# A change to a kernel

A Trainium2 kernel in raw Bass. Each change is traced through the code before it is run; then its result is given, and at the end why.

## The inputs

From the reference program:

~~~python
kernel_name = 'mk_metaformer_d1_conv_nchw256_r2_ce81ca'
~~~

The reference program's inputs, by name, type and shape:

~~~text
x: float32 [4, 128, 32, 32]
L0_conv_offset_w: float32 [27, 128, 3, 3]
L0_conv_offset_b: float32 [27]
L0_conv_dcn_w: float32 [128, 128, 3, 3]
L0_ffn_W_gat: float32 [128, 16]
L0_ffn_att_src: float32 [4, 4]
L0_ffn_att_dst: float32 [4, 4]
L0_ffn_b_gat: float32 [16]
L0_ffn_ln_gamma: float32 [16]
L0_ffn_ln_beta: float32 [16]
L0_ffn_W1: float32 [4, 128, 256]
L0_ffn_b1: float32 [4, 256]
L0_ffn_W2: float32 [4, 256, 128]
L0_ffn_b2: float32 [4, 128]
L0_ffn_edge_index: int32 [2, 524288]
~~~

## The kernel

This version passes the check below. Parts that the changes do not touch are left out, as marked.

~~~python
from contextlib import ExitStack
import concourse.bass as bass
from concourse import mybir
P = 128
ALU = mybir.AluOpType
ACT = mybir.ActivationFunctionType
AX = mybir.AxisListType
F32 = mybir.dt.float32
BF16 = mybir.dt.bfloat16
I32 = mybir.dt.int32
RMAX = bass.bass_isa.ReduceOp.max
class Steps:
    def __init__(self, sem):
        self.sem, self.base, self.n = sem, 0, 0
# ... lines 15 to 19 left out
def metaformer(nc, x, offw, offb, dcnw, wgat, att_s, att_d, b_gat, ln_g, ln_b, w1, b1, w2, b2, edges, out,
               general_always=False):
    B, C, H, W = x.shape
    HW = H * W
    M = B * HW
    NT = M // P
    TB = HW // P
    K = 9
    NOFF = 3 * K
    HEADS, NE = att_s.shape
# ... lines 30 to 35 left out
    NSEG = EC // SEG
    CAP = 56
    PCAP = 16
    PICKED = 104
    OWN = 56
    REST = 96
    SUB = 10
    NSUB = NT // 4
    PC = SUB * NSUB
    ROW = HEADS + HEADS * (NE + 1)
    VAL = HEADS * (NE + 1)
    LO = 64
    assert PC == OWN + REST // 4 and EC % SEG == 0 and NSEG * 2 == NT and M == LO * LO and NE == 4
    with ExitStack() as ctx:
        def sb(name, shape, dt=F32):
            return ctx.enter_context(nc.sbuf_tensor(name, shape, dt))
        def sem(name):
            return ctx.enter_context(nc.semaphore(name))
# ... lines 54 to 57 left out
        lo_rows = nc.dram_tensor("lo_rows", [PC, P], BF16)
# ... lines 59 to 66 left out
        def late(shape):
# ... lines 68 to 71 left out
            assert late_at[0] <= B * PH * PW
# ... lines 73 to 80 left out
        assert CELLS == 2 * YI
# ... lines 82 to 89 left out
        NSC, NST = 6912, 2 * K * C
        scratch = sb("scratch", [P, NSC])
        samp = scratch[:, NSC - NST:].rearrange("p (u k c) -> p u k c", u=2, k=K)
        ident = sb("ident", [P, P])
# ... lines 94 to 105 left out
        PARTS = 2
        CODES = PARTS * P
        GROUPS = NT // PARTS
# ... lines 109 to 111 left out
        edge_ring = scratch[:, 2048:2048 + RING * 2 * SEG].bitcast(I32).rearrange("p (r s e) -> p r s e", r=RING, s=2)
# ... lines 113 to 119 left out
        dve_gate = sb("dve_gate", [P, 64])
# ... lines 121 to 131 left out
        pairs1 = sb("pairs1", [P, NSEG * PCAP])
        pairs2 = sb("pairs2", [P, PICKED + 8])
        lost = sb("lost", [P, 2])
        pk_i = sb("pk_i", [P, 6, PC], I32)
        pk_src = sb("pk_src", [P, PC], I32)
        pk_row = sb("pk_row", [P, PC])
        pk_lo = sb("pk_lo", [P, PC], BF16)
        pk_lo_f = sb("pk_lo_f", [P, OWN])
        lo_digits = sb("lo_digits", [P // 2, P], BF16)
        pk_code = sb("pk_code", [P, PC])
        pk_hi = sb("pk_hi", [P, PC])
        pk_group = sb("pk_group", [P, PC])
        pk_void = sb("pk_void", [P, PC])
        pk_bound = sb("pk_bound", [P, 2, PC])
        pk_out = sb("pk_out", [P, 2, PC])
# ... lines 147 to 169 left out
        val = scratch[:, PAIRS:PAIRS + 2 * SUB * VAL].rearrange("p (u c v) -> p u c v", u=2, v=VAL)
        hi_hot = scratch[:, PAIRS + 2 * SUB * VAL:PAIRS + 2 * SUB * (VAL + NT)].rearrange("p (u c i) -> p u c i", u=2, i=NT)
        assert VAL + NT <= P // 2
        NR = 10
        code_hot = arena[:, AFTER:AFTER + NR * CODES].rearrange("p (r l) -> p r l", r=NR)
        assert SUB % NR == 0
        SPREAD = PAIRS + 2 * SUB * (VAL + NT)
        spread = scratch[:, SPREAD:SPREAD + NR * GROUPS * VAL].rearrange("p (r i v) -> p r i v", r=NR, i=GROUPS)
        GROUP = SPREAD + NR * GROUPS * VAL
        group_hot = scratch[:, GROUP:GROUP + 2 * SUB * GROUPS].rearrange("p (u c i) -> p u c i", u=2, i=GROUPS)
        assert GROUP + 2 * SUB * GROUPS <= 6656
        hid = scratch[:, 0:2048].rearrange("p (f t) -> p f t", f=4)
        wins_flat = scratch[:, PAIRS:PAIRS + NT * NE * NE]
        lost_to = scratch[:, PAIRS + NT * NE * NE:PAIRS + NT * NE * (NE + 2)].rearrange("p (n i e) -> p n i e", n=2, i=NT)
# ... lines 184 to 188 left out
        cmp = scratch[:, 6656:6912].rearrange("p (n i) -> p n i", n=8)
# ... lines 190 to 193 left out
        g_lohi = sb("g_lohi", [P, 2, GC])
        beta_mean = sb("beta_mean", [P, NE])
        act_gate = sb("act_gate", [P, 4])
        off_sb = arena[:, 0:NT * NOFF].rearrange("p (t c) -> p t c", c=NOFF)
        TK = NT * K
        OROWS = 8
        NCH = H // OROWS
        col_sums = scratch[:, NSC - 2 * OROWS * W - NOFF:NSC - NOFF].rearrange("p (u f) -> p u f", u=2)
        add_taps = scratch[:, NSC - NOFF:NSC]
        (py, px, cy, cx, hy0, hy1, hx0, hx1, mask) = (
            arena[:, NT * NOFF + n * TK:NT * NOFF + (n + 1) * TK].rearrange("p (t k) -> p t k", k=K) for n in range(9))
        (cy_i, cx_i, by_i, bx_i) = (
            arena[:, NT * NOFF + (9 + n) * TK:NT * NOFF + (10 + n) * TK].bitcast(I32).rearrange("p (t k) -> p t k", k=K)
            for n in range(4))
        at = AFTER + NR * CODES
# ... lines 209 to 216 stand in the diff
        UNITS = NE * NSUB
# ... lines 218 to 224 stand in the diff
            bounds = []
            for k, z in ((c0 + BLOCK, 4.5), (c0 + 1, -4.5)):
                rank = k * (1.0 - 1.0 / (9.0 * k) + z / (3.0 * k ** 0.5)) ** 3
                bounds.append(min(max(int((1.0 - rank / 64.0) * GROUPS), 0), GROUPS - 1))
            return bounds[0], bounds[1] + 1
        def step_window(s):
            bounds = [window(c) for c in range(s * SUB, (s + 1) * SUB)]
# ... lines 232 to 237 stand in the diff
        w_in, offw_in = sem("w_in"), sem("offw_in")
        ident_ready, ring_ready, pad_ready, add_ready = (sem(n) for n in ("ident_ready", "ring_ready", "pad_ready",
                                                                          "add_ready"))
        cols_done, cols_copied = sem("cols_done"), sem("cols_copied")
        e_in = [sem(f"e_in{r}") for r in range(RING)]
        pool_step = sem("pool_step")
        x_turned, x_copied = sem("x_turned"), sem("x_copied")
        var_ready, root_done = sem("var_ready"), sem("root_done")
        general_known = sem("general_known")
        g_rows_in = [[sem(f"general_{n}_in{u}") for n in ("src", "dst")] for u in range(2)]
        (g_step, g_free, g_edges_in, g_idx, g_lg, g_ex, g_spread, g_used, g_sums, g_gate) = (
            sem("general_" + n) for n in ("step", "free", "edges_in", "idx", "lg", "ex", "spread", "used", "sums",
                                          "gate"))
        normed, n_turned, n_copied = sem("normed"), sem("n_turned"), sem("n_copied")
        cells_out = [sem(f"cells_out{b}") for b in range(B)]
        off_done, off_read, mask_done = sem("off_done"), sem("off_read"), sem("mask_done")
        dve = sem("dve")
        sampled = sem("sampled")
        cells_in = [sem(f"cells_in{s}") for s in range(6)]
        scaled_a, scaled_v, turned, samp_ready, conv_done, conv_read = (
            sem(n) for n in ("scaled_a", "scaled_v", "turned", "samp_ready", "conv_done", "conv_read"))
        hot_ready, hist_done = sem("hot_ready"), sem("hist_done")
        hist_copied, hist_read = sem("hist_copied"), sem("hist_read")
        t_normed, t_turned, t_copied = sem("t_normed"), sem("t_turned"), sem("t_copied")
        shift_ready, t_normed_a, w_att_ready = sem("shift_ready"), sem("t_normed_a"), sem("w_att_ready")
        proj_done, proj_read, rows_ready, rows_out = (sem(n) for n in ("proj_done", "proj_read", "rows_ready", "rows_out"))
        amax_ready, amax_done, last_done = sem("amax_ready"), sem("amax_done"), sem("last_done")
        pair_idx_ready, pair_used = sem("pair_idx_ready"), sem("pair_used")
# ... lines 266 to 272 stand in the diff
        up_done, hid_ready, down_done, y_ready = sem("up_done"), sem("hid_ready"), sem("down_done"), sem("y_ready")
        sums_done = sem("sums_done")
        gates_ready, outputs_weighed, second_weighed = sem("gates_ready"), sem("outputs_weighed"), sem("second_weighed")
        dn_ready, dn_exp = sem("dn_ready"), sem("dn_exp")
        sc_ready, sc_exp = sem("sc_ready"), sem("sc_exp")
        res_ready, res_turned, res_copied, res_out = (sem(n) for n in ("res_ready", "res_turned", "res_copied", "res_out"))
        block = ctx.enter_context(nc.Block())
        PARAMS = [(offb_sb[:, :], offb.partition_broadcast(P)), (dcnw_sb[:, :, :], dcnw), (wgat_sb[:, 0:HE], wgat),
                  (w1_sb[:, :, :], w1.rearrange("e d f -> d e f")),
                  (w2_sb[:, :, :, :], w2.rearrange("e (f p) d -> p e f d", p=P)),
                  (b1_sb[:, :, :], b1),
                  (b2_sb[:, :, :], b2.partition_broadcast(P))]
        PARAMS += [(small[:, n, :], v.partition_broadcast(P)) for n, v in enumerate(
            (att_s.rearrange("h e -> (h e)"), att_d.rearrange("h e -> (h e)"), b_gat, ln_g, ln_b))]
        @block.sync
        def _(sp):
            for b in range(B):
                sp.dma_start(chan[:, b * HW:(b + 1) * HW], x[b].rearrange("c h w -> c (h w)")).then_inc(x_in[b], 16)
            sp.wait_ge(pad_ready, 1)
            sp.dma_start(offw_sb[:, :, 0:NOFF], offw).then_inc(offw_in, 16)
            for dst, src in PARAMS:
                sp.dma_start(dst, src).then_inc(w_in, 16)
            for b in range(B):
                sp.wait_ge(normed, b + 1)
                n = b * TB
                sp.dma_start(cells[b][:, 0:C].rearrange("(i p) c -> p i c", p=P), n_tok[:, n:n + TB, :]).then_inc(cells_out[b], 16)
                sp.dma_start(cells[b][P - W:HW - W, C:2 * C].rearrange("(i p) c -> p i c", p=P), n_tok[:, n + 1:n + TB, :])\
                    .then_inc(cells_out[b], 16)
                sp.dma_start(cells[b][0:P - W, C:2 * C], n_tok[W:P, n, :]).then_inc(cells_out[b], 16)
            def segment(it):
                if it >= RING:
                    sp.wait_ge(hot_ready, it - RING + 1)
                for s in range(2):
                    sp.dma_start(edge_ring[:, it % RING, s, :],
                                 edges[s].rearrange("(p e) -> p e", p=P)[:, it * SEG:(it + 1) * SEG]).then_inc(e_in[it % RING], 16)
            def rows(b):
                sp.wait_ge(rows_ready, b + 1)
                i = slice(b * TB, (b + 1) * TB)
                r = slice(b * HW, (b + 1) * HW)
                sp.dma_start(src_rows[r, :].rearrange("(i p) c -> p i c", p=P), trow[:, i, :]).then_inc(rows_out, 16)
                sp.dma_start(dst_rows[r, :].rearrange("(i p) c -> p i c", p=P), a_dst[:, i, :]).then_inc(rows_out, 16)
# ... lines 314 to 316 left out
                segment(it)
            rows(2)
            sp.wait_ge(picked, 1)
            for q in range(4):
                n = PICKED - OWN
                sp.dma_start(rest[:, q * n:(q + 1) * n], pairs2[32 * q:32 * q + 32, OWN:PICKED]).then_inc(rest_in, 16)
            def digits_in(p):
                sp.dma_start(lo_all[:, p % 2, :],
                             lo_rows[p * SUB:(p + 1) * SUB].rearrange("c p -> (c p)").partition_broadcast(P))\
                    .then_inc(lo_in[p % 2], 16)
            early = OWN // SUB
            sp.wait_ge(digits_copied, 1)
            sp.dma_start(lo_rows[0:early * SUB], lo_digits[0:early * SUB, :]).then_inc(lo_out, 16)
            sp.wait_ge(lo_out, 16)
# ... lines 331 to 344 stand in the diff
                digits_in(p)
            sp.wait_ge(general_known, 1)
            general = sp.value_load(general_i[0:1, 0:1], min_val=0, max_val=1)
            with sp.If(general == 1):
                with sp.Fori(0, EC // GC) as it:
                    sp.wait_ge(g_free, it + 1)
                    for s in range(2):
                        sp.dma_start(g_edge[:, s, :], edges[s].rearrange("(p e) -> p e", p=P)[:, bass.ds(it * GC, GC)])\
                            .then_inc(g_edges_in, 16)
            for g in range(NT // 4):
                sp.wait_ge(res_copied, g + 1)
                b, h = divmod(g, TB // 4)
                sp.dma_start(out[b].rearrange("c h w -> c (h w)")[:, h * 512:(h + 1) * 512],
                             chan[:, g * 512:(g + 1) * 512]).then_inc(res_out, 16)
            sp.wait_ge(res_out, 16 * (NT // 4))
        @block.gpsimd
        def _(pool):
            st = Steps(pool_step)
            st.add(nc.gpsimd.memset(ident[:, :], 0.0))
            pool.wait_ge(pool_step, st.now())
            nc.gpsimd.affine_select(out=ident[:, :], in_=ident[:, :], compare_op=ALU.not_equal, fill=1.0,
# ... lines 366 to 373 left out
            st.add(nc.gpsimd.iota(part_i[:, 0:1], [[0, 1]], base=0, channel_multiplier=1))
            st.add(nc.gpsimd.iota(by_i, [[0, B], [P // W, TB], [1, 3], [0, 3]], base=-1, channel_multiplier=0))
            st.add(nc.gpsimd.iota(bx_i, [[0, NT], [0, 3], [1, 3]], base=-1, channel_multiplier=0))
            st.add(nc.gpsimd.iota(lanes[:, :, :], [[4, LO // 4], [1, 4]], base=0, channel_multiplier=0,
                                  allow_small_or_imprecise_dtypes=True))
            assert st.n == POOL_CONST, st.n
            for c in range(0, PC, BLOCK):
                lo, hi = window(c)
                nc.gpsimd.memset(pk_bound[:, 0, c:c + BLOCK], float(lo))
                ins = nc.gpsimd.memset(pk_bound[:, 1, c:c + BLOCK], float(hi - 1))
            ins.then_inc(bounds_ready, 1)
            for t in range(NT):
                u = t % 2
                if t % TB == 0:
# ... lines 388 to 395 stand in the diff
                            bass.IndirectOffsetOnAxis(ap=idx_i[:, t, k:k + 1], axis=0))\
                            .then_inc(cells_in[3 * u + g], 16)
            pool.wait_ge(amax_ready, 1)
            nc.gpsimd.partition_all_reduce(amax[:, :], amax_p[:, :], P, RMAX).then_inc(amax_done, 1)
            pool.wait_ge(rows_out, 32 * B)
            for p in range(NSUB):
                u = p % GOT
                if p == 0:
                    pool.wait_ge(pair_idx_ready, 1)
                if p * SUB < OWN <= (p + 1) * SUB - 1:
                    pool.wait_ge(pair_idx_ready, 2)
                if p >= GOT:
                    pool.wait_ge(pair_used, p - GOT + 1)
                for c in range(SUB):
                    j = p * SUB + c
                    if j >= LEAD:
                        pool.wait_ge(spread_used, NR + j - LEAD + 1)
# ... lines 413 to 415 left out
            pool.wait_ge(lost_ready, 1)
            nc.gpsimd.partition_all_reduce(lost_all[:, :], lost[:, 0:1], P, RMAX).then_inc(lost_done, 1)
            pool.wait_ge(general_known, 1)
            general = pool.value_load(general_i[0:1, 0:1], min_val=0, max_val=1)
            with pool.If(general == 1):
                nc.gpsimd.memset(pool_gate[:, 0:2], 0.0).then_inc(g_gate, 1)
                with pool.Fori(0, EC // GC // 2) as it:
                    for u in range(2):
                        pool.wait_ge(g_idx, 2 * it + u + 1)
                        pool.wait_ge(g_gate, 2 * it + u + 1)
                        nc.gpsimd.tensor_tensor(pool_gate[:, 0:1], ident[:, 0:1], ident[:, 1:2], ALU.add).then_inc(g_gate, 1)
# ... lines 427 to 439 left out
        def _(pe):
            pe.wait_ge(ident_ready, 1)
            for b in range(B):
                pe.wait_ge(x_in[b], 16)
                for h in range(2):
# ... lines 445 to 447 left out
                    for q in range(4):
                        t = 4 * g + q
                        mm = nc.tensor.transpose(banks[6 + g % 2][:, q * P:(q + 1) * P], chan[:, t * P:(t + 1) * P], ident[:, :])
# ... lines 451 to 462 left out
            for b in range(B):
                pe.wait_ge(normed, b + 1)
                for h in range(2):
# ... lines 466 to 468 left out
                    for q in range(4):
                        mm = nc.tensor.transpose(banks[2 + g % 2][:, q * P:(q + 1) * P], n_tok[:, 4 * g + q, :], ident[:, :])
# ... lines 471 to 487 left out
            def turn(m):
# ... lines 489 to 491 left out
                for j in range(3):
                    for c in range(4):
                        mm = nc.tensor.matmul(banks[m % 2][:, j * P:(j + 1) * P], cell[:, t % 2, 3 * g + j, c, :], ident[:, :],
                                              is_transpose=True, start=(c == 0), stop=(c == 3))
                mm.then_inc(turned, 1)
            def weigh(m):
                t, g = divmod(m, 3)
                pe.wait_ge(samp_ready, m + 1)
                if g == 0 and t >= 2:
                    pe.wait_ge(conv_read, t - 1)
                for k in range(3 * g, 3 * g + 3):
                    mm = nc.tensor.matmul(banks[2 + t % 2][:, 0:C], samp[:, t % 2, k, :], dcnw_sb[:, k, :],
                                          start=(k == 0), stop=(k == K - 1))
                if g == 2:
                    mm.then_inc(conv_done, 1)
# ... lines 507 to 523 left out
            def turn_tokens(b, h, bank):
                for q in range(4):
                    mm = nc.tensor.transpose(banks[bank][:, q * P:(q + 1) * P], t_norm[b][:, 4 * h + q, :], ident[:, :])
# ... lines 527 to 534 left out
            def up(n, f):
                s, e = divmod(n, NE)
                pe.wait_ge(t_copied, s + 1)
                if n >= 1:
                    pe.wait_ge(hid_ready, NF * (n - 1) + f + 1)
                nc.tensor.matmul(banks[4 + f][:, :], w1_sb[:, e, f * P:(f + 1) * P], chan[:, s * 512:(s + 1) * 512],
                                 start=True, stop=True).then_inc(up_done, 1)
            def down(n):
                e = n % NE
                pe.wait_ge(hid_ready, NF * n + NF)
                if n >= 1:
                    pe.wait_ge(y_ready, n)
                for q in range(4):
                    for f in range(NF):
                        mm = nc.tensor.matmul(banks[6][:, q * C:(q + 1) * C],
                                              hid[:, (n % 2) * NF + f, q * P:(q + 1) * P], w2_sb[:, e, f, :],
                                              start=(f == 0), stop=(f == NF - 1))
                mm.then_inc(down_done, 1)
            pe.wait_ge(w_att_ready, 1)
            for m in range(3 * NT):
                turn(m)
                if m > 0:
                    weigh(m - 1)
                if m % 6 in HIST_SLOTS:
                    count_edges(m // 6, *HIST_SLOTS[m % 6])
# ... lines 560 to 565 stand in the diff
                if b >= 0 and m % 24 == 7:
                    pe.wait_ge(t_normed, b + 1)
                    pe.wait_ge(hist_read, 4 * (b + 1) + 1)
                    turn_tokens(b, 0, 7)
                if b >= 0 and m % 24 == 8:
                    pe.wait_ge(t_copied, 2 * b + 1)
                    turn_tokens(b, 1, 7)
# ... lines 573 to 582 stand in the diff
            nc.tensor.transpose(banks[2][0:early, 0:P], pk_lo_f[:, 0:early], ident[:, :]).then_inc(digits_turned, 1)
            up(n0 + 1, 0)
            up(n0 + 1, 1)
            pe.wait_ge(t_normed, B)
# ... lines 587 to 592 stand in the diff
            sum_part = [banks[0][:, 0:half], banks[1][:, 0:half]]
# ... lines 594 to 600 stand in the diff
            hv = hist_sb[:, :].rearrange("l (i h) -> l h i", h=2)
            for h in range(2):
                nc.tensor.matmul(banks[7][:, ROW:ROW + NT], fold[:, h, :], hv[:, h, :], start=(h == 0), stop=(h == 1))
            pe.wait_ge(rows_ready, B)
            nc.tensor.matmul(banks[7][:, 0:ROW], last_row[:, :], trow[:, NT - 1, :], start=True, stop=True)\
                .then_inc(last_done, 1)
            def dst_logits(p):
                pe.wait_ge(lo_ready, p + 1)
# ... lines 609 to 615 stand in the diff
                    for c in range(c0, c1):
                        at = (c - c0) * P
                        mm = nc.tensor.matmul(banks[(2, 3, 7)[g]][:, at:at + n], lo_turned[:, p % 2, c, :],
                                              a_dst_heads[:, :, i0:i0 + n // HEADS], start=True, stop=True)
                    mm.then_inc(dst_done, 1)
            def add_pairs(s, u, e, last=False):
                for col in QUARTER[e]:
                    pe.wait_ge(spread_ready, SUB * s + col + 1)
                    r = (s * SUB + col) % NR
                    lo, hi = window(s * SUB + col)
                    for q in range(PARTS):
# ... lines 627 to 647 stand in the diff
            general = pe.value_load(general_i[0:1, 0:1], min_val=0, max_val=1)
            with pe.If(general == 1):
                for h in range(2):
                    mm = nc.tensor.matmul(sum_part[h], zero_f[:, 0:P], zero_f[:, 0:half], start=True, stop=False)
                mm.then_inc(g_used, NR)
                with pe.Fori(0, EC // GC) as it:
                    for col in range(GC):
                        pe.wait_ge(g_spread, GC * it + col + 1)
                        for q in range(PARTS):
                            mm = nc.tensor.matmul(sum_part[q], code_hot[:, col % NR, q * P:(q + 1) * P],
                                                  spread[:, col % NR, :, :], start=False, stop=False)
                        mm.then_inc(g_used, 1)
                for h in range(2):
                    mm = nc.tensor.matmul(sum_part[h], zero_f[:, 0:P], zero_f[:, 0:half], start=False, stop=True)
                mm.then_inc(g_sums, 1)
            for g in range(NT // 4):
# ... lines 664 to 668 left out
                for q in range(4):
                    t = 4 * g + q
                    parts = [x_tok[:, t, :], y_of(t)[:, 0, :], y_of(t)[:, 1, :]]
                    for n, part in enumerate(parts):
                        mm = nc.tensor.matmul(banks[4 + g % 2][:, q * P:(q + 1) * P], part, ident[:, :],
# ... lines 674 to 676 left out
        def _(ac):
# ... lines 678 to 738 left out
            def evict(m):
                t, g = divmod(m, 3)
                ac.wait_ge(turned, m + 1)
# ... lines 742 to 765 left out
            n0 = 20
            hidden(n0, 1)
            ac.wait_ge(digits_turned, 1)
            early = OWN // SUB * SUB
# ... lines 770 to 778 left out
            def pair_exp(s):
                ac.wait_ge(pair_lg, s + 1)
                nc.scalar.activation(ex[:, :, :], lg[:, 3, :, :], ACT.Exp).then_inc(pair_ex, 1)
            for n in range(n0 + 1, PAIR_UNIT):
# ... lines 783 to 785 left out
            for p in range(NSUB):
                if PAIR_UNIT + p < UNITS:
                    hidden(PAIR_UNIT + p, 0)
                    hidden(PAIR_UNIT + p, 1)
                if p < NSUB - 1:
# ... lines 791 to 800 left out
            nc.scalar.sqrt(warm[:, 0:1], ident[:, 0:1])
            root(cmp[:, 1, :], 2 * B + 1)
            nc.scalar.activation(warm[:, 1:2], ident[:, 0:1], ACT.Exp)
# ... lines 804 to 820 left out
        def _(ve):
            st = Steps(dve)
            V = nc.vector
            def done(ins):
                st.add(ins)
                ve.wait_ge(dve, st.now())
# ... lines 827 to 844 left out
            V.memset(lost[:, :], 0.0)
            V.memset(fold[:, :, :], 0.0)
            done(V.memset(dve_gate[:, :], 0.0))
            ve.wait_ge(ident_ready, 1)
            for h in range(2):
                V.tensor_tensor(fold[:, h, h * LO:(h + 1) * LO], ident[:, 0:LO], ident[:, LO:P], ALU.add)
            done(V.tensor_tensor(add_taps, ident[:, 0:NOFF], ident[:, 32:32 + NOFF], ALU.add))
            V.tensor_tensor(add_taps, add_taps, ident[:, 64:64 + NOFF], ALU.add).then_inc(add_ready, 1)
# ... lines 853 to 871 left out
            def sampling(b):
# ... lines 873 to 913 left out
                V.tensor_copy(act_gate[:, 2:3], ident[:, 0:1]).then_inc(sampled, 1)
# ... lines 915 to 921 left out
            V.tensor_copy(act_gate[:, 3:4], ident[:, 0:1]).then_inc(w_att_ready, 1)
# ... lines 923 to 929 left out
            def residual(t):
                ve.wait_ge(conv_done, t + 1)
                V.tensor_tensor(x_tok[:, t, :], banks[2 + t % 2][:, 0:C], x_tok[:, t, :], ALU.add).then_inc(conv_read, 1)
                ve.wait_ge(conv_read, t + 1)
                done(V.bn_stats(stats[:, t, :], x_tok[:, t, :]))
# ... lines 935 to 938 left out
            def token_scale(b):
                i = slice(b * TB, (b + 1) * TB)
                s = stats[:, i, :]
                a, d, v = (st_a[:, j, i] for j in range(3))
                V.tensor_tensor(a, s[:, :, 1], s[:, :, 4], ALU.add)
                V.tensor_tensor(d, s[:, :, 1], s[:, :, 4], ALU.subtract)
                done(V.tensor_tensor(v, s[:, :, 2], s[:, :, 5], ALU.add))
                V.tensor_scalar(mean[:, i], a, 0.5, None, ALU.mult)
                done(V.tensor_tensor(d, d, d, ALU.mult))
                done(V.scalar_tensor_tensor(out=v, in0=d, scalar=C / 4.0, in1=v, op0=ALU.mult, op1=ALU.add))
                V.tensor_scalar(rstd[:, i], v, 1.0 / C, EPS_T, ALU.mult, ALU.add).then_inc(var_ready, 1)
# ... lines 950 to 956 left out
            def outputs(n):
                s, e = divmod(n, NE)
                ve.wait_ge(down_done, n + 1)
                V.tensor_tensor(y_img[s // 2][:, (s % 2) * 4:(s % 2) * 4 + 4, e, :],
                                banks[6][:, :].rearrange("p (q c) -> p q c", q=4),
                                b2_sb[:, e, :].unsqueeze(1).to_broadcast([P, 4, C]), ALU.add).then_inc(y_ready, 1)
# ... lines 963 to 969 left out
            def token_rows(b, bank):
# ... lines 971 to 978 left out
                V.tensor_copy(act_gate[:, 1:2], ident[:, 0:1]).then_inc(rows_ready, 1)
                V.tensor_copy(act_gate[:, 3:4], ident[:, 0:1]).then_inc(proj_read, 1)
# ... lines 981 to 994 left out
            def unpack_kept(it):
# ... lines 996 to 998 left out
                V.tensor_tensor(lost[:, 0:1], lost[:, 0:1], kept[:, CAP:CAP + 1], ALU.max)
                V.scalar_tensor_tensor(out=lost[:, 1:2], in0=kept[:, PCAP:PCAP + 1], scalar=float(M) + 0.5,
                                       in1=lost[:, 1:2], op0=ALU.is_gt, op1=ALU.max)
                V.tensor_copy(pairs1[:, it * PCAP:(it + 1) * PCAP], kept[:, 0:PCAP])
# ... lines 1003 to 1009 left out
            def pick_pairs(tops, left, r0, n, last):
                for r in range(r0 // 8, (r0 + n) // 8):
                    top = tops[:, 8 * r:8 * r + 8]
                    done(V.max(top, left))
                    done(V.match_replace(left, top, left, 0.0))
                if last:
                    done(V.max(tops[:, r0 + n:r0 + n + 8], left))
            def turn_keys():
                key, row = turned_keys
                done(V.tensor_scalar(key, pairs1[:, :], -1.0, None, ALU.add))
                V.tensor_scalar(row, key, 12, None, ALU.arith_shift_right)
                done(V.tensor_scalar(key, key, M - 1, None, ALU.bitwise_and))
                done(V.scalar_tensor_tensor(out=pairs1[:, :], in0=key, scalar=float(M), in1=row, op0=ALU.mult, op1=ALU.add))
                done(V.scalar_tensor_tensor(out=pairs1[:, :], in0=row, scalar=0.5, in1=pairs1[:, :],
                                            op0=ALU.is_gt, op1=ALU.mult))
            def unpack(c0, c1):
                c = slice(c0, c1)
                V.tensor_scalar(pk_void[:, c], pairs2[:, c], 0.5, 64.0, ALU.is_lt, ALU.mult)
                done(V.tensor_copy(pk_i[:, 0, c], pairs2[:, c]))
                V.tensor_scalar(pk_i[:, 1, c], pk_i[:, 0, c], M - 1, None, ALU.bitwise_and)
                done(V.tensor_scalar(pk_i[:, 2, c], pk_i[:, 0, c], 12, None, ALU.arith_shift_right))
                V.tensor_scalar(pk_i[:, 3, c], pk_i[:, 2, c], P - 1, None, ALU.bitwise_and)
                V.tensor_scalar(pk_i[:, 4, c], pk_i[:, 2, c], CODES - 1, None, ALU.bitwise_and)
                V.tensor_scalar(pk_i[:, 5, c], pk_i[:, 2, c], 8, None, ALU.arith_shift_right)
                V.tensor_scalar(pk_src[:, c], pk_i[:, 1, c], -1.0, float(M - 1), ALU.mult, ALU.add)
                done(V.tensor_scalar(pk_i[:, 0, c], pk_i[:, 2, c], 7, None, ALU.arith_shift_right))
                if c0 == 0:
                    V.tensor_copy(pk_lo_f[:, c], pk_i[:, 3, c])
                done(V.tensor_copy(pk_lo[:, c], pk_i[:, 3, c]))
                V.tensor_copy(act_gate[:, 2:3], ident[:, 0:1]).then_inc(pair_idx_ready, 1)
                V.tensor_copy(pk_code[:, c], pk_i[:, 4, c])
                V.tensor_tensor(pk_group[:, c], pk_i[:, 5, c], pk_void[:, c], ALU.add)
                V.tensor_tensor(pk_hi[:, c], pk_i[:, 0, c], pk_void[:, c], ALU.add)
                ve.wait_ge(bounds_ready, 1)
                V.tensor_tensor(pk_out[:, 0, c], pk_i[:, 5, c], pk_bound[:, 0, c], ALU.is_lt)
                done(V.tensor_tensor(pk_out[:, 1, c], pk_i[:, 5, c], pk_bound[:, 1, c], ALU.is_gt))
                done(V.tensor_tensor(pk_out[:, 0, c], pk_out[:, 0, c], pk_out[:, 1, c], ALU.max))
                done(V.scalar_tensor_tensor(out=pk_out[:, 0, c], in0=pk_void[:, c], scalar=0.5, in1=pk_out[:, 0, c],
                                            op0=ALU.is_lt, op1=ALU.mult))
                done(V.tensor_reduce(lost_out[:, 0:1], pk_out[:, 0, c], AX.X, ALU.max))
                done(V.tensor_tensor(lost[:, 0:1], lost[:, 0:1], lost_out[:, 0:1], ALU.max))
# ... lines 1051 to 1064 left out
            def spread_column(u, col, code, lo=0, hi=GROUPS):
# ... lines 1066 to 1070 left out
            def hots(s, u):
                c = slice(s * SUB, (s + 1) * SUB)
                lo, hi = step_window(s)
                i0, i1 = NT // GROUPS * lo, NT // GROUPS * hi
                if s >= 2:
                    ve.wait_ge(spread_ready, SUB * (s - 1))
                one_hots(hi_hot[:, u, :, i0:i1], pk_hi[:, c], SUB, i0, i1)
                st.add(one_hots(group_hot[:, u, :, lo:hi], pk_group[:, c], SUB, lo, hi))
                ve.wait_ge(dve, st.now())
            def dst_sums(s, u):
                lo, hi = step_window(s)
                i0, i1 = NT // GROUPS * lo, NT // GROUPS * hi
                w = i1 - i0
                for g, (c0, c1) in enumerate(DGROUPS):
                    ve.wait_ge(dst_done, len(DGROUPS) * s + g + 1)
                    n = c1 - c0
                    got = banks[(2, 3, 7)[g]][:, 0:n * P].rearrange("p (c f) -> p c f", c=n)[:, :, 0:HEADS * w]
# ... lines 1088 to 1093 stand in the diff
            def turned_digits(s):
                ve.wait_ge(lo_in[s % 2], 16 * (s // 2 + 1))
                V.tensor_scalar(lo_turned[:, s % 2, :, :].rearrange("p c n -> p (c n)"), lo_all[:, s % 2, :], part_f[:, 0:1],
                                None, ALU.is_equal).then_inc(lo_ready, 1)
            def weighted(s, u):
                ve.wait_ge(pair_ex, s + 1)
                done(messages(u, src_got[:, s % GOT, :, :], SUB))
                V.tensor_copy(act_gate[:, 1:2], ident[:, 0:1]).then_inc(pair_used, 1)
            def spreads(s, u, e):
                for col in QUARTER[e]:
                    ve.wait_ge(spread_used, SUB * s + col + 1)
                    n = s * SUB + col
                    spread_column(u, col, pk_code[:, n:n + 1], *window(n)).then_inc(spread_ready, 1)
            def own_logits():
# ... lines 1108 to 1137 left out
            for m in range(3 * NT):
# ... lines 1139 to 1151 left out
                if j == 2:
                    if it > 0:
                        residual(2 * it - 1)
                    hot(1)
                if b >= 0 and m % 24 == 2:
                    token_scale(b)
                if j == 5:
                    residual(2 * it)
# ... lines 1160 to 1162 left out
                    token_rows(b, 7)
                if it + 1 < NSEG:
                    if j == 3:
                        edge_keys(it + 1)
                        keep(0)
                        keep(1)
                    if j == 4:
                        keep(2)
                        keep(3)
                        keep(4)
                    if j == 5:
                        keep(5)
                        keep(6)
                else:
# ... lines 1177 to 1231 stand in the diff
            for p in range(NSUB):
# ... lines 1233 to 1253 stand in the diff
                    own_rows()
            outputs(UNITS - 1)
            ve.wait_ge(lost_done, 1)
            V.tensor_scalar(general_i[:, :], lost_all[:, :], 0.5, None, ALU.is_gt).then_inc(general_known, 1)
            ve.wait_ge(sums_done, 1)
            ve.wait_ge(general_known, 1)
            general = ve.value_load(general_i[0:1, 0:1], min_val=0, max_val=1)
            with ve.If(general == 1):
                V.tensor_copy(big, rows4)
                V.tensor_copy(act_gate[:, 1:2], ident[:, 0:1]).then_inc(g_free, 1)
                V.tensor_copy(act_gate[:, 2:3], ident[:, 0:1]).then_inc(g_step, 1)
                G_STEPS = 5
                with ve.Fori(0, EC // GC // 2) as it:
                    for u in range(2):
# ... lines 1268 to 1279 left out
                        V.tensor_scalar(dve_gate[0:1, 0:1], iota_f[0:1, 0:1], 0.0, None, ALU.add).then_inc(g_free, 1)
                        ve.wait_ge(g_used, GC * (2 * it + u) + NR)
                        one_hots(group_hot[:, 0, 0:GC, :], g_lohi[:, 1, :], GC, 0, GROUPS)
# ... lines 1283 to 1291 left out
                        assert gs.n == G_STEPS, gs.n
# ... lines 1293 to 1347 left out
            V.tensor_copy(act_gate[:, 2:3], ident[:, 0:1]).then_inc(gates_ready, 1)
# ... lines 1349 to 1379 left out
~~~

## The check

Each version is built for the chip and then run in the instruction-level simulator with its race detector on. The run must end, and the outputs must be finite and agree with the reference within bounds. A version can fail by a data race, a semaphore race, a deadlock, NaN or inf, wrong values, a read of memory that it has not written, or a refusal by the build. The simulator fills memory that was never written with NaN and refuses most reads of bytes that still belong to an earlier tile. The race detector takes semaphore waits and drains, with what follows from them, as order. Queue order serves between TensorE's matmuls and transposes, except in the row-tile case below; on another engine it does not order a compute instruction's write after an earlier compute instruction's read, whatever the distance. It also counts as data races, when nothing orders them, two engines on one PSUM bank and 32-partition quadrant, reads included; two matmuls from different row tiles of one tiling mode into one bank and quadrant; and two Pool instructions in which different Q7 cores both read or both write the same 16 partitions, the cores being counted from each operand's start partition. A wait on an engine's compute instruction covers its earlier compute instructions. Most reads of SBUF or PSUM bytes last written under another tensor's name are refused, padding included.

## Change 1, to the kernel above

~~~diff
--- before.py
+++ after.py
@@ -209,8 +209,9 @@
         bigf = arena[:, at:at + NT * VAL]
         big = bigf[:, :].rearrange("p (i h f) -> p i h f", h=HEADS, f=NE + 1)
         at += NT * VAL
-        rest = scratch[0:32, 4096:4096 + 4 * (PICKED - OWN)]
-        rest_top = scratch[0:32, 4096 + 4 * (PICKED - OWN):4096 + 4 * (PICKED - OWN) + REST + 8]
+        rest = scratch[0:32, NSC - 4 * (PICKED - OWN) - REST - 8:NSC - REST - 8]
+        rest_top = scratch[0:32, NSC - REST - 8:NSC]
+        assert GROUP + 2 * SUB * GROUPS <= NSC - 4 * (PICKED - OWN) - REST - 8
         dst_part = arena[:, at:at + 4 * NT * HEADS].rearrange("p (c h i) -> p c h i", c=4, i=NT)
         turned_keys = [scratch[:, 4096 + n * SEG:4096 + (n + 1) * SEG].bitcast(I32) for n in range(2)]
         POOL_CONST = 8
@@ -218,7 +219,7 @@
         PAIR_UNIT = 24
         FIRST_UP = 33
         HIST_SLOTS = {3: (0, 14), 4: (14, CAP // 2)}
-        LEAD = 17
+        LEAD = 25
         BLOCK = 5
         def window(c):
             c0 = c // BLOCK * BLOCK
@@ -232,6 +233,7 @@
             return min(b[0] for b in bounds), max(b[1] for b in bounds)
         CORNERS = 12
         BY_ACT = 7
+        AHEAD = 4
         QUARTER = [range(0, 2), range(2, 5), range(5, 7), range(7, SUB)]
         banks = [ctx.enter_context(nc.psum_tensor(f"bank{n}", [P, 512], F32)) for n in range(8)]
         x_in = [sem(f"x_in{b}") for b in range(B)]
@@ -266,7 +268,8 @@
         picked, rest_in, rest_picked, rest_out = (sem(n) for n in ("picked", "rest_in", "rest_picked", "rest_out"))
         lost_ready, lost_done = sem("lost_ready"), sem("lost_done")
         pair_in = [sem(f"pair_in{u}") for u in range(GOT)]
-        pair_lg, pair_ex, last_read, bounds_ready = sem("pair_lg"), sem("pair_ex"), sem("last_read"), sem("bounds_ready")
+        pair_lg, pair_ex, last_read, bounds_ready, dst_read = (sem(n) for n in (
+            "pair_lg", "pair_ex", "last_read", "bounds_ready", "dst_read"))
         digits_turned, digits_copied = sem("digits_turned"), sem("digits_copied")
         lo_out, lo_in, lo_ready, dst_done = sem("lo_out"), [sem(f"lo_in{u}") for u in range(2)], sem("lo_ready"), sem("dst_done")
         spread_ready, spread_used = sem("spread_ready"), sem("spread_used")
@@ -331,14 +334,18 @@
             digits_in(0)
             rows(3)
             digits_in(1)
+            sp.wait_ge(lo_ready, 1)
+            digits_in(2)
             sp.wait_ge(rest_picked, 1)
             for q in range(4):
                 n = REST // 4
                 sp.dma_start(pairs2[32 * q:32 * q + 32, OWN:PC], rest_top[:, q * n:(q + 1) * n]).then_inc(rest_out, 16)
+            sp.wait_ge(lo_ready, 2)
+            digits_in(3)
             sp.wait_ge(pair_idx_ready, 2)
             sp.dma_start(lo_rows[early * SUB:PC].rearrange("c p -> p c"), pk_lo[:, early * SUB:PC],
                          allow_slow_non_contiguous=True).then_inc(lo_out, 16)
-            for p in range(2, NSUB):
+            for p in range(4, NSUB):
                 if p == early:
                     sp.wait_ge(lo_out, 32)
                 sp.wait_ge(lo_ready, p - 1)
@@ -388,8 +395,8 @@
                     pool.wait_ge(cells_out[t // TB], 48)
                     pool.wait_ge(sampled, t // TB + 1)
                 for g in range(3):
-                    if t >= 2:
-                        pool.wait_ge(turned, 3 * (t - 2) + g + 1)
+                    if 3 * t + g >= AHEAD:
+                        pool.wait_ge(turned, 3 * t + g - AHEAD + 1)
                     for k in range(3 * g, 3 * g + 3):
                         nc.gpsimd.indirect_dma_start(
                             cell[:, u, k, :, :].rearrange("p c f -> p (c f)"), None, squares[t // TB],
@@ -560,6 +567,8 @@
                 n, f = divmod(m - FIRST_UP, 3)
                 if n >= 0 and f < NF:
                     up(n, f)
+                if m == 3 * NT - 1:
+                    weigh(m)
                 if n >= 1 and f == NF:
                     down(n - 1)
                 b = m // 24 - 1
@@ -573,10 +582,8 @@
                 if b >= 0 and m % 24 == 18:
                     pe.wait_ge(hist_read, 4 * (b + 1) + 3)
                     project(b, 7)
-            weigh(3 * NT - 1)
             n0 = (3 * NT - FIRST_UP) // 3 - 1
             assert (3 * NT - FIRST_UP) % 3 == 0 and n0 == 20
-            down(n0)
             pe.wait_ge(pair_idx_ready, 1)
             pe.wait_ge(conv_read, NT - 1)
             early = OWN // SUB * SUB
@@ -587,6 +594,7 @@
             turn_tokens(B - 1, 0, 0)
             pe.wait_ge(t_normed_a, 1)
             turn_tokens(B - 1, 1, 1)
+            down(n0)
             pe.wait_ge(conv_read, NT)
             project(B - 1, 3)
             half = NT // 2 * VAL
@@ -594,7 +602,6 @@
             for h in range(2):
                 mm = nc.tensor.matmul(sum_part[h], zero_f[:, 0:P], zero_f[:, 0:half], start=True, stop=False)
             mm.then_inc(spread_used, NR)
-            down(n0 + 1)
             up(n0 + 2, 0)
             up(n0 + 2, 1)
             pe.wait_ge(hist_copied, 1)
@@ -609,7 +616,7 @@
                 if p == 0:
                     pe.wait_ge(last_read, 1)
                 else:
-                    pe.wait_ge(pair_lg, p)
+                    pe.wait_ge(dst_read, p)
                 lo, hi = step_window(p)
                 i0, n = NT // GROUPS * lo, NT // GROUPS * (hi - lo) * HEADS
                 for g, (c0, c1) in enumerate(DGROUPS):
@@ -627,21 +634,22 @@
                         mm = nc.tensor.matmul(sum_part[q][:, lo * VAL:hi * VAL], code_hot[:, r, q * P:(q + 1) * P],
                                               spread[:, r, 0:hi - lo, :], start=False, stop=(last and col == SUB - 1))
                     mm.then_inc(sums_done if last and col == SUB - 1 else spread_used, 1)
-            down(n0 + 2)
+            down(n0 + 1)
+            dst_logits(0)
             up(n0 + 3, 0)
             up(n0 + 3, 1)
-            dst_logits(0)
+            down(n0 + 2)
+            dst_logits(1)
             down(n0 + 3)
             assert n0 + 4 == PAIR_UNIT
             for p in range(NSUB):
                 n = PAIR_UNIT + p
-                if p < NSUB - 1:
-                    dst_logits(p + 1)
-                if n < UNITS:
-                    up(n, 0)
-                    up(n, 1)
+                up(n, 0)
+                up(n, 1)
                 for e in range(NE):
-                    if e == 3 and n < UNITS:
+                    if e == 2 and p < NSUB - 2:
+                        dst_logits(p + 2)
+                    if e == 3:
                         down(n)
                     add_pairs(p, p % 2, e, last=(p == NSUB - 1))
             pe.wait_ge(general_known, 1)
@@ -1088,6 +1096,7 @@
                     done(V.tensor_tensor(dst_part[:, 0:n, :, 0:w], got.rearrange("p c (h i) -> p c h i", i=w),
                                          hi_hot[:, u, c0:c1, i0:i1].unsqueeze(2).to_broadcast([P, n, HEADS, w]), ALU.mult))
                     done(V.tensor_reduce(dst_got[:, u, c0:c1, :], dst_part[:, 0:n, :, 0:w], AX.X, ALU.add))
+                V.tensor_copy(act_gate[:, 1:2], ident[:, 0:1]).then_inc(dst_read, 1)
             def logits(s, u):
                 ve.wait_ge(pair_in[s % GOT], 16 * SUB * (s // GOT + 1))
                 exponents(done, src_got[:, s % GOT, :, :], dst_got[:, u, :, :], SUB).then_inc(pair_lg, 1)
@@ -1177,55 +1186,53 @@
                     if j == 2:
                         turn_keys()
                     if j == 3:
-                        pick_pairs(pairs2, pairs1[:, :], 0, 32, False)
+                        pick_pairs(pairs2, pairs1[:, :], 0, 24, False)
                     if j == 4:
-                        pick_pairs(pairs2, pairs1[:, :], 32, 32, False)
-                    if j == 5:
-                        pick_pairs(pairs2, pairs1[:, :], 64, PICKED - 64, True)
+                        pick_pairs(pairs2, pairs1[:, :], 24, 16, False)
                 n, late_out = divmod(m - FIRST_UP - 8, 3)
                 if n >= 0 and late_out == 0:
                     outputs(n)
+                if m == 3 * NT - 1:
+                    pick_pairs(pairs2, pairs1[:, :], 40, 16, False)
             n0 = 20
-            V.tensor_scalar(lost[:, 0:1], lost[:, 0:1], lost[:, 1:2], None, ALU.max)
-            done(V.tensor_copy(dve_gate[:, 1:2], ident[:, 0:1]))
-            V.tensor_tensor(lost[:, 0:1], lost[:, 0:1], pairs2[:, PICKED:PICKED + 1], ALU.max).then_inc(picked, 1)
             unpack(0, OWN)
+            residual(NT - 1)
+            token_scale(B - 1)
+            hots(0, 0)
             add_counts(NSEG - 1)
             ve.wait_ge(hist_read, NSEG)
             V.tensor_copy(hist_sb[0:LO, :], hist_acc[0:LO, 0:LO])
             V.tensor_copy(hist_sb[LO:P, :], hist_acc[LO:P, LO:2 * LO]).then_inc(hist_copied, 1)
-            outputs(n0 - 1)
-            residual(NT - 1)
-            token_scale(B - 1)
-            hots(0, 0)
             token_inverse(B - 1)
             i = slice((B - 1) * TB, NT)
             V.scalar_tensor_tensor(out=shift[:, i], in0=mean[:, i], scalar=-1.0, in1=rstd[:, i],
                                    op0=ALU.mult, op1=ALU.mult).then_inc(shift_ready, 1)
             token_norm(B - 1, 4)
+            outputs(n0 - 1)
+            pick_pairs(pairs2, pairs1[:, :], OWN, PICKED - OWN, True)
+            V.tensor_scalar(lost[:, 0:1], lost[:, 0:1], lost[:, 1:2], None, ALU.max)
+            done(V.tensor_copy(dve_gate[:, 1:2], ident[:, 0:1]))
+            V.tensor_tensor(lost[:, 0:1], lost[:, 0:1], pairs2[:, PICKED:PICKED + 1], ALU.max).then_inc(picked, 1)
             outputs(n0)
-            ve.wait_ge(rest_in, 64)
-            pick_pairs(rest_top, rest, 0, 40, False)
             token_rows(B - 1, 3)
             V.tensor_reduce(amax_p[:, :], trow[:, :, 0:HEADS].rearrange("p i h -> p h i"), AX.X, ALU.max)\
                 .then_inc(amax_ready, 1)
             V.tensor_copy(a_dst_heads[:, :, :], a_dst[:, :, :].rearrange("p i h -> p h i"))
             turned_digits(0)
-            pick_pairs(rest_top, rest, 40, 16, False)
-            outputs(n0 + 1)
+            ve.wait_ge(rest_in, 64)
+            pick_pairs(rest_top, rest, 0, 24, False)
             ve.wait_ge(last_done, 1)
             V.tensor_copy(count[:, :], banks[7][:, ROW:ROW + NT])
             V.tensor_copy(last_tok[:, :], banks[7][:, 0:ROW]).then_inc(last_read, 1)
-            pick_pairs(rest_top, rest, 56, 40, True)
+            outputs(n0 + 1)
+            turned_digits(1)
+            pick_pairs(rest_top, rest, 24, 24, False)
+            dst_sums(0, 0)
+            outputs(n0 + 2)
+            hots(1, 1)
+            pick_pairs(rest_top, rest, 48, 48, True)
             done(V.tensor_tensor(lost[0:32, 0:1], lost[0:32, 0:1], rest_top[:, REST:REST + 1], ALU.max))
             V.tensor_copy(act_gate[:, 1:2], ident[:, 0:1]).then_inc(rest_picked, 1)
-            outputs(n0 + 2)
-            turned_digits(1)
-            dst_sums(0, 0)
-            ve.wait_ge(rest_out, 64)
-            unpack(OWN, PC)
-            V.tensor_scalar(lost[:, 0:1], lost[:, 0:1], 1.0 if general_always else 0.0, None, ALU.add)\
-                .then_inc(lost_ready, 1)
             ve.wait_ge(amax_done, 1)
             logits(0, 0)
             weighted(0, 0)
@@ -1233,21 +1240,24 @@
                 u = p % 2
                 spreads(p, u, 0)
                 if p < NSUB - 1:
-                    hots(p + 1, 1 - u)
+                    if p > 0:
+                        hots(p + 1, 1 - u)
                     dst_sums(p + 1, 1 - u)
+                if p < NSUB - 2:
+                    turned_digits(p + 2)
                 spreads(p, u, 1)
                 if p < NSUB - 1:
                     logits(p + 1, 1 - u)
-                if 0 < p and PAIR_UNIT + p <= UNITS:
-                    outputs(PAIR_UNIT + p - 1)
+                outputs(PAIR_UNIT + p - 1)
                 spreads(p, u, 2)
                 if p < NSUB - 1:
                     weighted(p + 1, 1 - u)
-                if p < NSUB - 2:
-                    turned_digits(p + 2)
+                if p == 0:
+                    ve.wait_ge(rest_out, 64)
+                    unpack(OWN, PC)
+                    V.tensor_scalar(lost[:, 0:1], lost[:, 0:1], 1.0 if general_always else 0.0, None, ALU.add)\
+                        .then_inc(lost_ready, 1)
                 spreads(p, u, 3)
-                if p == 0:
-                    outputs(n0 + 3)
                 if p == 1:
                     own_logits()
                 if p == 6:
~~~

### Trace

1. Hunks in order.
- `rest`/`rest_top` move in `scratch`, with a new assert.
- `LEAD` goes 17 to 25 (Pool pair gathers, `spread_used`).
- `AHEAD = 4`.
- New semaphore `dst_read`.
- SP: `digits_in(2)` and `digits_in(3)` move around the `rest_out` DMAs; the loop starts at 4.
- Pool: the `turned` wait of the cell gathers.
- PE: `weigh(95)` enters the loop; `down(20..22)` and `dst_logits(0), (1)` are re-placed; `dst_logits(p)` waits `dst_read`; the NSUB loop is reordered.
- DVE: `dst_sums` increments `dst_read`; the picks are re-cut; `unpack`, `picked`, `hots`, `outputs`, `turned_digits` and `lost_ready` are re-placed.

2. Sizes. `M == LO*LO` gives 4096, NT=32, NSUB=8, PC=80, GROUPS=16, UNITS=32. The B and C definitions are consistent with B=4, TB=8, C=128. With NSC=6912, `rest` is columns 6616:6808 (192 wide) and `rest_top` is 6808:6912 (104 = REST+8). `PAIRS` is left out. At 2048, where `hid` ends, and VAL=20, GROUP is 2048+1040+3200=6288 and its end 6608, which meets the new assert `<= 6616`. The old bound of 6656 alone would not prove it.

3. Can the new region hit live data? It lies in `samp` u=1, columns 5760:6912. Its last reader is `weigh(95)` on PE. DVE runs `residual(NT - 1)`, which waits `conv_done` 32, and increments `picked` only afterwards; SP waits `picked` before writing `rest`. `rest_top` is written by DVE after that too. `cmp` at 6656:6912 overlaps as well; the printed use `root(cmp[:, 1, :]...)` is after the pair loop. DVE waits `rest_out` 64 in p=0, so the DMA read has ended before any use after that wait. `spread` (3088:6288) no longer overlaps the rest buffers, which matters because `spreads(0,·,0..2)` now runs before the `rest_out` wait.

4. `hots(0, 0)` and `hots(1, 1)`: `group_hot` is 6288:6448 and 6448:6608, also in `samp` u=1. `hots(0,0)` follows `residual(31)`, so PE has finished both `weigh(95)` and the earlier `count_edges` at m=94. `hots(1,1)` stops 8 columns short of `rest`, which is still being picked.

5. Pick ranges. `pairs1`: r = 0..2 at j=3, 3..4 at j=4, 5..6 at m=95, then 7..12 with `last`, writing `pairs2[:,104:112]`. Columns 0:56 are complete before `unpack(0, OWN)`. `rest_top`: 0..2, 3..5, 6..11, with `last` writing 96:104. Nothing is missing or repeated. The `lost` updates are separated by `done` from each other and from the later unpack; a max is indifferent to their new order.

6. Does the late second unpack starve anyone? Pool's wait `pair_idx_ready, 2` falls at p=5 (50 < 56 <= 59). DVE supplies it in p=0 after `weighted(1,1)`, which needs gathers only through j=19. Those are below LEAD=25. `hots(5)` at p=4 is the first DVE use past column 56. `lost_ready` is awaited by Pool only after its gathers. Raising LEAD loosens one wait: j=25 needs `spread_used` 11. `src_got` slots are still guarded by `pair_used`.

7. SP digits. `digits_in(2)` reuses `lo_all` slot 0 after `lo_ready` 1; `digits_in(3)` reuses slot 1 after `lo_ready` 2; `digits_in(4)` waits 3. Rows 0:50 come from the first `lo_rows` store, and p=5 waits `lo_out` 32. `turned_digits(2)` waits `lo_in[0]` 32; `digits_in(4)` increments it only after `lo_ready` 3, so no two loads share the count. The SP waits are `lo_ready` 1, `rest_picked`, `lo_ready` 2, `pair_idx_ready` 2. DVE produces 1, 2, `rest_picked`, then index 2, none needing a later SP item: `turned_digits(1)` needs `digits_in(1)`, issued before all of them, and `turned_digits(2)` needs only `digits_in(2)`. No cycle here.

8. `dst_read`. `dst_sums(s)` ends each group with `done(V.tensor_reduce...)`, then a copy increments the count. `dst_logits(p)` waits `dst_read >= p`, so banks 2, 3 and 7 have been read. The Trainium skill's PSUM page makes collisions a matter of bank and quadrant, reads included; this wait covers the whole banks. `dst_logits(0)` waits `last_read`. Its bank 3 is freed by `rows_ready`, and its bank 2 by `digits_copied` through SP, `lo_in` and `lo_ready`. `lo_turned` slot reuse: `turned_digits(p+2)` follows `dst_sums(p+1)`, whose `dst_done` lies past `dst_logits(p)`.

9. PE prologue against DVE. `weigh(95)` now precedes `down(19)`. It needs `samp_ready` 96; the producing lines are left out, but the printed hidden work in the loop does not need `down(19)`. `down(19)` needs `y_ready` 19, from `outputs(18)` at m=95 ((95-41)/3=18).
Then the digits transpose needs unpack 1; `up(21)` needs `hid_ready` 41 and 42; token turns need `token_norm`; `down(20)` needs `outputs(19)`, placed before `picked`. `outputs(20)` then needs `down(20)`, already issued before `project`. PE's last-token matmul needs `rows_ready` 4, after `outputs(20)`. `down(21)` needs `y_ready` 21, met.
DVE then takes `last_done`, `outputs(21)`, `turned_digits(1)`, `dst_sums(0)`, matching PE's `down(21)`, `dst_logits(0)`. PE `down(22)` needs `outputs(21)`; DVE `outputs(22)` needs `down(22)`; `dst_logits(1)` needs `dst_sums(0)`; `down(23)` needs `outputs(22)`. Acyclic.

10. Hidden buffers. `hid` has two unit slots. `hidden(22)` needs `down(20)`, and PE issues it before `up(22)`; `hidden(23)` needs `down(21)`, issued before `up(23)`. The waits inside `hidden` are left out, but even a wait on the immediately preceding unit has its `down` issued before the next blocking `up`.

11. NSUB loop. At p=0, PE does `up(24)`, adds 0 and 1, `dst_logits(2)`, add 2, `down(24)`, add 3. DVE does spreads 0, `dst_sums(1)`, `turned_digits(2)`, spreads 1, `logits(1)`, `outputs(23)`, spreads 2, `weighted(1)`, unpack, spreads 3. `dst_logits(2)` needs `lo_ready` 3 and `dst_read` 2, both before spreads 1. `down(24)` needs `y_ready` 24 from `outputs(23)`. `weighted(1)` needs ACT after `hidden(24)`, whose ups are already issued.
At p=3 the same holds with `dst_logits(5)`, `down(27)`, `outputs(26)`; spreads ring waits `spread_used` 31..40, i.e. columns 20..29 used by the previous trip, whose add 3 depends on `outputs(25)` in DVE p=2. At p=7, `up(31)` and `down(31)` are in range; outputs 23..30 run in the loop and `outputs(UNITS - 1)` after it. The removed guards were true throughout.

12. Pool `AHEAD`. With m=3t+g the wait is `turned >= m-3`, formerly m-5: m=4 waits 1, m=6 waits 3, m=95 waits 92. Stricter, so the cell slot (reused every 6) stays safe. Could it deadlock? `turn(m-4)` uses gather m-4, already issued. Only a scaler running four groups ahead of a turn would close a cycle; the scaling loop lines are left out, so a small risk stays.

13. Weighing. No fault shows. The riskiest access is the SP write of `rest` over `samp` u=1, closed by `residual(NT - 1)` before `.then_inc(picked, 1)`. The next is `dst_logits` two steps ahead, closed by `pe.wait_ge(dst_read, p)`. The residual risk is a hang or overlap through left-out lines. The forecast is a pass.

Verdict before the run: it passes the check (chance of passing: 82 in 100).

### Result

The version passed the check.

## Why change 1 passed

A near version failed with a data race:

~~~text
RaceCondition: Single-core race (core 0)
WRITE(scratch) without proper synchronization with prior op READ(scratch) that updates rest_out to 64, but this WRITE only waited on rest_out >= 0. The prior op is SDMA packets on HWDGE queue of SP (qSPDynamicHW) engines 0,1,2,3,4,5,6,7,8,9,10,11,12,13,14,15 (#80 on engine 0).
Prior Instruction I-158 :  SP DMACopy out=[dt.float32@pairs2_set+10808:[[112, 32], [1, 24]]] in=[dt.float32@scratch_set+4360:[[6912, 32], [1, 24]]] queue=qSPDynamicHW mode=Copy oob_is_err=True cce_op=AluOpType.bypass single_packet=False ant_dge_precooked=False  update:S[rest_out]+=16
[cut]
~~~

From that version to this one:

~~~diff
--- before.py
+++ after.py
@@ -210,6 +210,7 @@
         big = bigf[:, :].rearrange("p (i h f) -> p i h f", h=HEADS, f=NE + 1)
         at += NT * VAL
-        rest = scratch[0:32, 4096:4096 + 4 * (PICKED - OWN)]
-        rest_top = scratch[0:32, 4096 + 4 * (PICKED - OWN):4096 + 4 * (PICKED - OWN) + REST + 8]
+        rest = scratch[0:32, NSC - 4 * (PICKED - OWN) - REST - 8:NSC - REST - 8]
+        rest_top = scratch[0:32, NSC - REST - 8:NSC]
+        assert GROUP + 2 * SUB * GROUPS <= NSC - 4 * (PICKED - OWN) - REST - 8
         dst_part = arena[:, at:at + 4 * NT * HEADS].rearrange("p (c h i) -> p c h i", c=4, i=NT)
         turned_keys = [scratch[:, 4096 + n * SEG:4096 + (n + 1) * SEG].bitcast(I32) for n in range(2)]
~~~

The change brings `spreads(0, 0, 0)` to `spreads(0, 0, 2)` ahead of `ve.wait_ge(rest_out, 64)`; in the kernel before it, that wait stood ahead of every `spreads` call. Safety now rests on addresses: `rest_top = scratch[0:32, NSC - REST - 8:NSC]` is columns 6808:6912 and `rest` is 6616:6808. If `PAIRS` is 2048 (not printed) and `HEADS` 4, `spread` is 3088:6288 and `group_hot` ends at 6608. The new assert enforces the latter bound for any values.

The near version kept `rest_top` at 4288:4392. Its message shows SP's `rest_out` DMA reading `scratch_set+4360`, 24 wide. That is 4288 + 72, the q = 3 piece, read into `pairs2` column 56. The racing WRITE waited only on `rest_out >= 0`. The writer is cut from the message. Likely it is `spread_column` in DVE's first pair step: ring slots 3 and 4 cover 4048:4688 under the same values.

The rule comes from the message: a compute write over bytes that a DMA reads must be ordered after that DMA's completion. The old `samp` bytes at the new place are safe because `residual(NT - 1)` waits for the last convolution before DVE increments `picked`, which SP awaits before filling `rest`.

On a chip. No chip run of this version is shown, and a pass in the simulator leaves that open.

The trace in hindsight. The forecast was right. Step 3 decided it: it says `spread` no longer overlaps the rest buffers and that this matters because three spread groups precede the wait. The near run shows an unordered write over the `rest_out` DMA's source, which fits that overlap, though its message does not name the writer.

Step 11 is false at "The removed guards were true throughout": `0 < p and PAIR_UNIT + p <= UNITS` was false at p=0, where `outputs(n0 + 3)` ran after `spreads(p, u, 3)`. That call moved earlier; the step's own order for p=0 already has it in the new place.

Step 2 rested on unprinted `PAIRS`; steps 9, 10 and 12 on left-out bodies. The pass settles the doubts about a hang in step 12 and about left-out overlaps in step 13, for the simulator only.

To carry over. When a wait on a DMA's completion is moved later past writes into a shared scratch buffer, compute the column ranges of those writes and of the DMA's source; with nothing else that orders the writes after the DMA, only writes that share no bytes with the source are safe, and on the same partitions that means disjoint ranges.
